# A change to a kernel

A Trainium2 kernel in Tile for eight cores. Each change is traced through the code before it is run; then its result is given, and at the end why.

## The inputs

From the reference program:

~~~python
kernel_name = 'mk_conv_seq_d4_conv_nchw256_d85dd5'
~~~

The reference program's inputs, by name, type and shape, before any split over the cores:

~~~text
x: bfloat16 [1, 256, 64, 64]
L0_conv_Wf: bfloat16 [256, 256]
L0_conv_Wg: bfloat16 [256, 256]
L0_conv_Wh: bfloat16 [256, 256]
L0_conv_Wv: bfloat16 [256, 256]
L0_conv_Wm: bfloat16 [256, 256]
L1_conv_wq: bfloat16 [32, 256]
L1_conv_bq: bfloat16 [32]
L1_conv_wk: bfloat16 [32, 256]
L1_conv_bk: bfloat16 [32]
L1_conv_wv: bfloat16 [256, 256]
L1_conv_bv: bfloat16 [256]
L1_conv_gamma: bfloat16 [1]
L2_conv_Wq: bfloat16 [256, 256]
L2_conv_bq: bfloat16 [256]
L2_conv_Wk: bfloat16 [256, 256]
L2_conv_bk: bfloat16 [256]
L2_conv_Wv: bfloat16 [256, 256]
L2_conv_bv: bfloat16 [256]
L2_conv_Wo: bfloat16 [256, 256]
L2_conv_bo: bfloat16 [256]
L3_conv_g_w: bfloat16 [128, 256]
L3_conv_g_b: bfloat16 [128]
L3_conv_theta_w: bfloat16 [128, 256]
L3_conv_theta_b: bfloat16 [128]
L3_conv_phi_w: bfloat16 [128, 256]
L3_conv_phi_b: bfloat16 [128]
L3_conv_W_w: bfloat16 [256, 128]
L3_conv_W_b: bfloat16 [256]
~~~

## The kernel

This version passes the check below.

~~~python
import concourse.bass as bass
from concourse import mybir
from concourse.kernels.custom_comms.mesh import tile_mesh_allgather_device, tile_mesh_alltoall_device
from concourse.masks import make_identity
AF = mybir.ActivationFunctionType
ALU = mybir.AluOpType
BF = mybir.dt.bfloat16
F32 = mybir.dt.float32
RG = [list(range(8))]
BANK = 2048
KEYS = [0, 1, 2, 3]
def input_shard_spec():
    return {}
class Acc:
    def __init__(self, total, make):
        self.tile = None
        self.total = total
        self.done = 0
        self.make = make
        self.group = None
def when_done(accs, fn):
    g = [len(accs), fn]
    for a in accs:
        a.group = g
def mix(a, b):
    t = [((i + 0.5) / len(a), 0, x) for i, x in enumerate(a)] + [((i + 0.5) / len(b), 1, x) for i, x in enumerate(b)]
    return [x for _, _, x in sorted(t, key=lambda y: y[:2])]
class Kern:
    def __init__(self, tc, ins, outs):
        self.tc, self.nc, self.ins, self.out = tc, tc.nc, ins, outs[0]
        self.queue = []
        self.pending = []
        self.par = 0
        self.posts = []
        self.fill = []
        self.sbanks = ((0, 3), (3, 3))
        self.n = 0
        self.kv = {}
    def name(self, s):
        self.n += 1
        return f"{s}{self.n}"
    def ps(self, bank, shape, dt=F32, nm="m"):
        return self.psum.tile(shape, dt, name=self.name(nm), offset=bank * BANK)
    def sb(self, shape, dt, nm):
        return self.const.tile(shape, dt, name=nm)
    def tmp(self, shape, dt, tag, bufs=2):
        return self.work.tile(shape, dt, name=self.name(tag), tag=tag, bufs=bufs)
    def unit(self, banks):
        nc = self.nc
        S = self.ps(self.sbanks[self.par][0], [128, len(banks) * 512], nm="S")
        self.par ^= 1
        runs = []
        for b, bank in enumerate(banks):
            i = 0
            while i < len(bank):
                j = i + 1
                while j < len(bank) and bank[j]["id"] == bank[i]["id"] and bank[j]["qc"] == bank[j - 1]["qc"] + 128:
                    j += 1
                runs.append((i, b, (j - i) * 128, bank[i]))
                i = j
        for i, b, n, pc in sorted(runs, key=lambda r: (r[0], r[1])):
            o = b * 512 + i * 128
            nc.tensor.matmul(S[:, o : o + n], pc["k"], pc["q"](pc["qc"], n), start=True, stop=True)
        used = sum(len(b) for b in banks) * 128
        P = self.tmp([128, 1536], BF, "P", 4)
        bias = banks[0][0].get("bias")
        if bias is None:
            nc.scalar.activation(P[:, :used], S[:, :used], AF.Exp)
        else:
            nc.scalar.activation(P[:, :used], S[:, :used], AF.Exp, bias=bias)
        self.pending.append([
            (P[:, b * 512 + i * 128 : b * 512 + i * 128 + 128], pc["pv"]) for b, bank in enumerate(banks) for i, pc in enumerate(bank)
        ])
        if len(self.pending) > 2:
            self.pv()
        if self.posts:
            self.posts[0][0] -= 1
            if self.posts[0][0] <= 0:
                self.posts.pop(0)[1]()
        elif self.fill:
            self.fill.pop(0)()
    def pv(self):
        for lhsT, (acc, (lo, hi), rhs) in self.pending.pop(0):
            if acc.tile is None:
                acc.tile = acc.make()
            acc.done += 1
            self.nc.tensor.matmul(acc.tile[:, lo:hi], lhsT, rhs, start=acc.done == 1, stop=acc.done == acc.total)
            if acc.done == acc.total and acc.group:
                acc.group[0] -= 1
                if acc.group[0] == 0:
                    acc.group[1]()
    def emit(self):
        n = self.sbanks[self.par][1]
        k = 1
        while k < min(n, len(self.queue)) and self.queue[k][0].get("bias") is self.queue[0][0].get("bias"):
            k += 1
        u, self.queue = self.queue[:k], self.queue[k:]
        self.unit(u)
    def attend(self, banks):
        self.queue += banks
        while len(self.queue) >= self.sbanks[self.par][1]:
            self.emit()
    def finish(self, accs):
        while any(a.done < a.total for a in accs):
            if self.queue:
                self.emit()
            else:
                self.pv()
    def step(self):
        if self.posts:
            self.posts.pop(0)[1]()
        elif self.queue:
            self.emit()
        else:
            self.pv()
    def need(self, layer, keys):
        for p in keys:
            while (layer, p) not in self.kv:
                self.step()
    def evac_T(self, srcs, dst, bank, rows=128, eng=None):
        nc = self.nc
        pt = self.ps(bank, [128, len(srcs), rows], BF, "pt")
        for i, s in enumerate(srcs):
            nc.tensor.transpose(pt[:, i, :], s, self.ident[:rows, :rows])
        if eng is nc.scalar:
            nc.scalar.copy(dst, pt[:])
        else:
            nc.vector.tensor_copy(dst, pt[:])
    def load_w(self, key, nm, eng=None):
        o, c = self.ins[key].shape
        P = min(o, 128)
        t = self.sb([P, max(1, o // 128), c], BF, nm + "_n")
        (eng or self.nc.sync).dma_start(t[:], self.ins[key][:, :].rearrange("(k p) c -> p k c", p=P))
        return t
    def wT(self, nat, nm, bank, eng=None):
        P, ko, c = nat.shape
        t = self.sb([128, c // 128, ko * P], BF, nm + "T")
        srcs = [nat[:, k, kc * 128 : (kc + 1) * 128] for kc in range(c // 128) for k in range(ko)]
        self.evac_T(srcs, t[:].rearrange("p a (k o) -> p (a k) o", k=ko), bank, P, eng)
        return t
    def col(self, key, nm, rep=1):
        nc = self.nc
        n = self.ins[key].shape[0]
        p = min(n, 128)
        raw = self.sb([p * rep, max(1, n // 128)], BF, nm + "_r")
        for r in range(rep):
            nc.sync.dma_start(raw[r * p : (r + 1) * p, :], self.ins[key][:].rearrange("(k p) -> p k", p=p))
        f = self.sb([p * rep, max(1, n // 128)], F32, nm)
        nc.vector.tensor_copy(f[:], raw[:])
        return f, raw
    def run(self):
        tc = self.tc
        with tc.sbuf_pool(name="const", bufs=1) as self.const, tc.sbuf_pool(name="work", bufs=2) as self.work, tc.psum_pool(
            name="ps", bufs=1
        ) as self.psum:
            with tc.manual_schedule(engines={mybir.EngineType.PE, mybir.EngineType.Activation}):
                self.body()
    def body(self):
        nc, ins = self.nc, self.ins
        sb = self.sb
        Wf = self.load_w("L0_conv_Wf", "Wf", nc.scalar)
        Wg = self.load_w("L0_conv_Wg", "Wg", nc.scalar)
        pid = nc.sync.partition_id()
        xf = ins["x"][0].rearrange("c h w -> c (h w)")
        xs = sb([128, 2, 16, 32], BF, "xs")
        for kc in range(2):
            v = xf[kc * 128 : (kc + 1) * 128, :].rearrange("c (nb n) -> c nb n", n=256)
            nc.sync.dma_start(xs[:, kc], v[:, :, bass.ds(pid * 32, 32)])
        Wh = self.load_w("L0_conv_Wh", "Wh")
        xo = sb([128, 2, 4, 128], BF, "xo")
        for kc in range(2):
            v = xf[kc * 128 : (kc + 1) * 128, :].rearrange("c (p m) -> c p m", p=4)
            nc.sync.dma_start(xo[:, kc], v[:, :, bass.ds(pid * 128, 128)])
        xo = xo[:].rearrange("c k p m -> c k (p m)")
        warm = sb([128, 512], BF, "warm")
        nc.vector.memset(warm[:].bitcast(F32), 0.0)
        self.ident = sb([128, 128], BF, "ident")
        make_identity(nc, self.ident[:])
        KZ = sb([128, 16, 256], BF, "KZ")
        QT = sb([128, 4, 8, 8, 16], BF, "QT")
        kzf = KZ[:].rearrange("p a b -> p (a b)").bitcast(F32)
        qzf = QT[:].rearrange("d p r o n -> d (p r o n)").bitcast(F32)
        nc.vector.memset(kzf[:, 0:512], 0.0)
        nc.vector.memset(qzf[:, 0:512], 0.0)
        nc.vector.memset(kzf[:, 512:2048], 0.0)
        nc.gpsimd.memset(qzf[:, 512:2048], 0.0)
        V0 = sb([128, 2, 16, 33], BF, "V0")
        nc.gpsimd.memset(V0[:, :, :, 32:33], 1.0)
        s0 = 32.0 ** -0.5
        def spin(n):
            pw = self.ps(5, [128, 512])
            for i in range(n):
                nc.tensor.matmul(pw[:], warm[:, 0:128], warm[:], start=True, stop=True)
        spin(4)
        WfT = self.wT(Wf, "Wf", 0, nc.scalar)
        WgT = self.wT(Wg, "Wg", 1)
        spin(5)
        def qproj(p, hf, bank, split=False):
            pq = self.ps(bank, [32, 16, 32])
            for nb in range(16):
                for kc in range(2):
                    o = p * 64 + hf * 32
                    nc.tensor.matmul(pq[:, nb], xs[:, kc, nb], WfT[:, kc, o : o + 32], start=kc == 0, stop=kc == 1)
            dst = QT[0:32, p, hf * 4 : hf * 4 + 4].rearrange("d r o n -> d (r o) n")
            src = pq[:].rearrange("d n x -> d x n")
            if split:
                nc.scalar.activation(dst[:, 0:16], src[:, 0:16], AF.Copy, scale=s0)
                nc.vector.tensor_scalar(dst[:, 16:32], src[:, 16:32], s0, None, ALU.mult)
            else:
                nc.vector.tensor_scalar(dst, src, s0, None, ALU.mult)
        def kproj(i, bank, split=False):
            pk = self.ps(bank, [32, 2, 256])
            for j in range(2):
                for kc in range(2):
                    nc.tensor.matmul(pk[:, j], xs[:, kc, 2 * i + j], WgT[:, kc, :], start=kc == 0, stop=kc == 1)
            dst = KZ[0:32, 2 * i : 2 * i + 2, :]
            if split:
                nc.scalar.copy(dst[:, 0], pk[:, 0])
                nc.vector.tensor_copy(dst[:, 1], pk[:, 1])
            else:
                nc.vector.tensor_copy(dst, pk[:])
        W = {}
        def vprep():
            W["h"] = self.wT(Wh, "Wh", 6)
        def vproj(oc, bank):
            pv = self.ps(bank, [128, 16, 32])
            for kc in range(2):
                nc.tensor.matmul(
                    pv[:].rearrange("o a b -> o (a b)"),
                    W["h"][:, kc, oc * 128 : (oc + 1) * 128],
                    xs[:, kc].rearrange("c a b -> c (a b)"),
                    start=kc == 0, stop=kc == 1,
                )
            nc.vector.tensor_copy(V0[:, oc, :, 0:32], pv[:])
        qproj(0, 0, 6, True)
        kproj(0, 7, True)
        vprep()
        def pre1():
            kproj(1, 7)
            vproj(0, 6)
        def pre2():
            kproj(2, 7)
            vproj(1, 6)
        stats = sb([128, 56], F32, "stats")
        wnat = {}
        for key, nm in (
            ("L0_conv_Wv", "Wv0"), ("L0_conv_Wm", "Wm0"), ("L1_conv_wq", "wq1"), ("L1_conv_wk", "wk1"), ("L1_conv_wv", "wv1"),
        ):
            wnat[nm] = self.load_w(key, nm)
        W["bk1"], _ = self.col("L1_conv_bk", "bk1", 4)
        bv1, _ = self.col("L1_conv_bv", "bv1")
        gr = sb([128, 1], BF, "gam_r")
        nc.sync.dma_start(gr[:], ins["L1_conv_gamma"][:].unsqueeze(0).broadcast_to([128, 1]))
        for key, nm in (
            ("L2_conv_Wq", "q2"), ("L2_conv_Wk", "k2"), ("L2_conv_Wv", "v2"), ("L2_conv_Wo", "o2"),
            ("L3_conv_theta_w", "t3"), ("L3_conv_phi_w", "p3"), ("L3_conv_g_w", "g3"), ("L3_conv_W_w", "w3"),
        ):
            wnat[nm] = self.load_w(key, nm)
        def prep_out0a():
            W["v0"] = self.wT(wnat["Wv0"], "Wv0", 7)
        def prep_out0b():
            t = sb([128, 2, 256], BF, "WvmT")
            pw = self.ps(7, [128, 2, 256])
            for hd in range(2):
                for m in range(2):
                    nc.tensor.matmul(pw[:, hd], wnat["Wm0"][:, m, hd * 128 : (hd + 1) * 128], W["v0"][:, m, :], start=m == 0, stop=m == 1)
            nc.vector.tensor_copy(t[:], pw[:])
            W["vm"] = t
        def rep4(nm, out):
            def f():
                t = self.wT(wnat[nm], nm, 7)
                r = sb([128, 2, 4, 32], BF, nm + "r")
                for i in range(4):
                    nc.vector.tensor_copy(r[:, :, i, :], t[:])
                W[out] = r
            return f
        def prep1b():
            gm = sb([128, 1], F32, "gam")
            nc.vector.tensor_copy(gm[:], gr[:])
            gbv = sb([128, 2], F32, "gbv")
            nc.vector.tensor_scalar(gbv[:], bv1[:], gm[:, 0:1], None, ALU.mult)
            W["gam"], W["gbv"] = gm, gbv
        def prepw(nm, out=None):
            def f():
                W[out or nm] = self.wT(wnat[nm], nm, 7)
            return f
        def bias_through(nm, wT, b, braw, n):
            pb = self.ps(7, [128, 2])
            for ch in range(2):
                for kc in range(n):
                    nc.tensor.matmul(pb[:, ch : ch + 1], wT[:, kc, ch * 128 : (ch + 1) * 128], braw[:, kc : kc + 1], start=kc == 0, stop=kc == n - 1)
            t = sb([128, 2], F32, nm)
            nc.vector.tensor_tensor(t[:], pb[:], b[:], ALU.add)
            return t
        def prep2():
            W["bq2"], _ = self.col("L2_conv_bq", "bq2")
            _, bvr = self.col("L2_conv_bv", "bv2")
            bo, _ = self.col("L2_conv_bo", "bo2")
            W["bo2"] = bias_through("bo2p", W["o2"], bo, bvr, 2)
        def prep3():
            W["bt3"], _ = self.col("L3_conv_theta_b", "bt3")
            _, bgr = self.col("L3_conv_g_b", "bg3")
            bw, _ = self.col("L3_conv_W_b", "bw3")
            W["bo3"] = bias_through("bo3p", W["w3"], bw, bgr, 1)
        self.fill = [pre1, pre2] + [lambda i=i: kproj(i, 7) for i in range(3, 8)] + [
            lambda: qproj(0, 1, 7),
            prep_out0a, prep_out0b, prep1b, rep4("wq1", "q1"), rep4("wk1", "k1"), prepw("wv1", "v1"),
            lambda: qproj(1, 0, 7), lambda: qproj(1, 1, 7),
            prepw("q2"), prepw("k2"), prepw("v2"),
            lambda: qproj(2, 0, 7), lambda: qproj(2, 1, 7),
            prepw("o2"), prep2, prepw("t3"), prepw("p3"), prepw("g3"), prepw("w3"), prep3,
            lambda: qproj(3, 0, 7), lambda: qproj(3, 1, 7),
        ]
        fills = {1: 16, 2: 21, 3: 30}
        nfill = len(self.fill)
        X = {i: sb([128, 2, 512], F32, f"X{i}") for i in (1, 2, 3)}
        XB = {i: sb([128, 2, 512], BF, f"XB{i}") for i in (1, 2, 3)}
        q1 = sb([128, 512], BF, "q1t")
        q2 = sb([128, 2, 512], BF, "q2t")
        q3 = sb([128, 512], BF, "q3t")
        kv = self.kv
        sh3 = sb([128, 1], F32, "sh3")
        nc.gpsimd.memset(sh3[:], -24.0)
        def gather(key, blocks, src, w):
            n = len(blocks)
            dst = sb([128, 8, n, w], BF, self.name("kv"))
            tile_mesh_allgather_device(
                self.tc, dst[:].rearrange("p r n w -> p r (n w)"), src[:].rearrange("p n w -> p (n w)"),
                "R p f -> S p R f", replica_groups=RG,
            )
            for i, p in enumerate(blocks):
                kv[key, p] = dst[:, :, i, :]
        def rng(blocks):
            return slice(blocks[0] * 128, blocks[-1] * 128 + 128)
        def proj1(p):
            xb, sl = XB[1], rng([p])
            src = sb([128, 1, 386], BF, f"kvs1_{p}")
            nc.gpsimd.memset(src[:, :, 384:386], 1.0)
            pp = self.ps(7, [128, 384])
            for kc in range(2):
                nc.tensor.matmul(pp[:, 0:128], W["q1"][:, kc].rearrange("c a b -> c (a b)"), xb[:, kc, sl], start=kc == 0, stop=kc == 1)
            for kc in range(2):
                nc.tensor.matmul(pp[:, 128:384], xb[:, kc, sl], W["v1"][:, kc, :], start=kc == 0, stop=kc == 1)
            nc.vector.tensor_copy(src[:, 0, 0:384], pp[:])
            gather(1, [p], src, 386)
        def projq1(p):
            sl = rng([p])
            pp = self.ps(7, [128, 128])
            for kc in range(2):
                nc.tensor.matmul(pp[:], W["k1"][:, kc].rearrange("c a b -> c (a b)"), XB[1][:, kc, sl], start=kc == 0, stop=kc == 1)
            nc.vector.tensor_scalar(q1[:, sl], pp[:], W["bk1"][:, 0:1], None, ALU.add)
            for ch in range(2):
                nc.vector.tensor_scalar(X[1][:, ch, sl], X[1][:, ch, sl], W["gbv"][:, ch : ch + 1], None, ALU.add)
        def proj2(p):
            sl, xb = rng([p]), XB[2]
            src = sb([128, 516], BF, self.name("kvs2_"))
            vv = src[:, 256:516].rearrange("p (h e) -> p h e", e=65)
            nc.gpsimd.memset(vv[:, :, 64:65], 1.0)
            pp = self.ps(7, [128, 512])
            for hp in range(2):
                for kc in range(2):
                    nc.tensor.matmul(pp[:, hp * 128 : hp * 128 + 128], W["k2"][:, kc, hp * 128 : hp * 128 + 128], xb[:, kc, sl], start=kc == 0, stop=kc == 1)
            for kc in range(2):
                nc.tensor.matmul(pp[:, 256:512], xb[:, kc, sl], W["v2"][:, kc, :], start=kc == 0, stop=kc == 1)
            nc.vector.tensor_copy(src[:, 0:256], pp[:, 0:256])
            nc.vector.tensor_copy(vv[:, :, 0:64], pp[:, 256:512].rearrange("p (h e) -> p h e", e=64))
            dst = sb([128, 8, 516], BF, f"kv2_{p}")
            tile_mesh_allgather_device(self.tc, dst[:], src[:], "R p f -> S p R f", replica_groups=RG)
            kv[2, p] = dst
        def projq2(blocks):
            nb, sl, xb = len(blocks), rng(blocks), XB[2]
            pp = self.ps(7, [128, 2, nb * 128])
            for ch in range(2):
                for kc in range(2):
                    nc.tensor.matmul(pp[:, ch], W["q2"][:, kc, ch * 128 : ch * 128 + 128], xb[:, kc, sl], start=kc == 0, stop=kc == 1)
            for ch in range(2):
                nc.vector.tensor_scalar(q2[:, ch, sl], pp[:, ch], W["bq2"][:, ch : ch + 1], 0.125, ALU.add, ALU.mult)
            for ch in range(2):
                nc.vector.tensor_scalar(X[2][:, ch, sl], X[2][:, ch, sl], W["bo2"][:, ch : ch + 1], None, ALU.add)
        def proj3(blocks):
            nb, sl, xb = len(blocks), rng(blocks), XB[3]
            src = sb([128, nb, 258], BF, self.name("kvs3_"))
            nc.gpsimd.memset(src[:, :, 256:258], 1.0)
            pp = self.ps(7, [128, 2, nb, 128])
            for kc in range(2):
                nc.tensor.matmul(pp[:, 0].rearrange("p n t -> p (n t)"), W["p3"][:, kc, :], xb[:, kc, sl], start=kc == 0, stop=kc == 1)
            for i, p in enumerate(blocks):
                for kc in range(2):
                    nc.tensor.matmul(pp[:, 1, i], xb[:, kc, rng([p])], W["g3"][:, kc, :], start=kc == 0, stop=kc == 1)
            nc.vector.tensor_copy(src[:, :, 0:256].rearrange("p n (a t) -> p a n t", a=2), pp[:])
            gather(3, blocks, src, 258)
        def projq3(blocks):
            nb, sl, xb = len(blocks), rng(blocks), XB[3]
            pp = self.ps(7, [128, nb * 128])
            for kc in range(2):
                nc.tensor.matmul(pp[:], W["t3"][:, kc, :], xb[:, kc, sl], start=kc == 0, stop=kc == 1)
            nc.vector.tensor_scalar(q3[:, sl], pp[:], W["bt3"][:, 0:1], None, ALU.add)
            for ch in range(2):
                nc.vector.tensor_scalar(X[3][:, ch, sl], X[3][:, ch, sl], W["bo3"][:, ch : ch + 1], None, ALU.add)
        def l0_banks(p, abank):
            acc = Acc(256, lambda: self.ps(abank, [128, 8 * 33], nm="acc"))
            banks = []
            for half in range(2):
                for nb in range(16):
                    for oc in range(2):
                        bank = []
                        for b in range(4):
                            r = half * 4 + b
                            bank.append(dict(
                                id=(nb, oc), k=KZ[:, nb, oc * 128 : oc * 128 + 128],
                                q=lambda c, n: QT[:, p].rearrange("d r o n -> d (r o n)")[:, c : c + n], qc=r * 128,
                                pv=(acc, (r * 33, r * 33 + 33), V0[:, oc, nb, :]),
                            ))
                        banks.append(bank)
            return acc, banks
        def l0_post(p, acc):
            sl = rng([p])
            zo = sb([128, 8, 32], BF, f"zo{p}")
            zT = sb([128, 2, 128], BF, f"zT{p}")
            def s0():
                av = acc.tile[:].rearrange("q (r e) -> q r e", e=33)
                st = stats[:, p * 8 : p * 8 + 8]
                nc.vector.tensor_copy(st, av[:, :, 32])
                rc = self.tmp([128, 8], F32, "rc")
                nc.vector.reciprocal(rc[:], st)
                z = sb([128, 8, 32], BF, f"z{p}")
                nc.vector.tensor_tensor(z[:], av[:, :, 0:32], rc[:].unsqueeze(2).broadcast_to([128, 8, 32]), ALU.mult)
                tile_mesh_alltoall_device(self.tc, zo[:], z[:], replica_groups=RG)
            def s1():
                zf = zo[:].rearrange("q r e -> q (r e)")
                self.evac_T([zf[:, 0:128], zf[:, 128:256]], zT[:], 7)
            def s2():
                pp = self.ps(7, [128, 2, 128])
                for ch in range(2):
                    for kc in range(2):
                        nc.tensor.matmul(pp[:, ch], W["vm"][:, kc, ch * 128 : ch * 128 + 128], zT[:, kc, :], start=kc == 0, stop=kc == 1)
                nc.vector.tensor_tensor(XB[1][:, :, sl], pp[:], xo[:, :, sl], ALU.add)
                nc.vector.tensor_tensor(X[1][:, :, sl], pp[:], xo[:, :, sl], ALU.add)
            s0()
            self.posts += [[3, s1], [1, s2], [1, lambda: proj1(p)], [1, lambda: projq1(p)]]
        def l1_acc(bank):
            return Acc(32, lambda: self.ps(bank, [128, 257], nm="acc"))
        def l1_banks(accs, keys):
            self.need(1, keys)
            pieces = [(p, r, qb) for p in keys for r in range(8) for qb in accs]
            banks = []
            for i in range(0, len(pieces), 4):
                j = len(banks) % 4
                bank = []
                for p, r, qb in pieces[i : i + 4]:
                    t = kv[1, p][:, r]
                    bank.append(dict(
                        id=(p, r), k=t[32 * j : 32 * j + 32, 0:128],
                        q=lambda c, n, j=j: q1[32 * j : 32 * j + 32, c : c + n], qc=qb * 128,
                        pv=(accs[qb], (0, 257), t[:, 128:385]),
                    ))
                banks.append(bank)
            return banks
        def l1_post(qb, acc):
            sl = rng([qb])
            on = sb([128, 256], BF, self.name("on1"))
            def s0():
                t = acc.tile
                st = stats[:, 32 + qb : 33 + qb]
                rc = self.tmp([128, 8], F32, "rc")
                nc.vector.tensor_copy(st, t[:, 256:257])
                nc.vector.reciprocal(rc[:, 0:1], st)
                nc.vector.tensor_scalar(on[:], t[:, 0:256], rc[:, 0:1], None, ALU.mult)
            def s1():
                pt = self.ps(7, [128, 2, 128], BF, "pt")
                for ch in range(2):
                    nc.tensor.transpose(pt[:, ch], on[:, ch * 128 : ch * 128 + 128], self.ident[:])
                nc.vector.scalar_tensor_tensor(XB[2][:, :, sl], pt[:], W["gam"][:, 0:1], X[1][:, :, sl], ALU.mult, ALU.add)
                nc.vector.scalar_tensor_tensor(X[2][:, :, sl], pt[:], W["gam"][:, 0:1], X[1][:, :, sl], ALU.mult, ALU.add)
            s0()
            self.posts += [[1, s1], [1, lambda: proj2(qb)], [1, lambda: projq2([qb])]]
        def l2_acc(bank):
            return Acc(128, lambda: self.ps(bank, [128, 260], nm="acc"))
        def l2_banks(acc, qb, keys):
            self.need(2, keys)
            banks = []
            for p in keys:
                for hp in range(2):
                    for g in range(2):
                        for hh in range(2):
                            bank = []
                            for r in range(g * 4, g * 4 + 4):
                                t = kv[2, p][:, r]
                                h = hp * 2 + hh
                                bank.append(dict(
                                    id=(hh, p, r), k=t[64 * hh : 64 * hh + 64, hp * 128 : hp * 128 + 128],
                                    q=lambda c, n, hh=hh, hp=hp: q2[64 * hh : 64 * hh + 64, hp, c : c + n], qc=qb * 128,
                                    pv=(acc, (h * 65, h * 65 + 65), t[:, 256 + h * 65 : 321 + h * 65]),
                                ))
                            banks.append(bank)
            return banks
        def l2_post(acc, qb):
            sl = rng([qb])
            on = sb([128, 4, 64], BF, f"on2_{qb}")
            oT = sb([128, 2, 128], BF, f"oT{qb}")
            def s0():
                av = acc.tile[:].rearrange("q (h e) -> q h e", e=65)
                st = stats[:, 36 + qb * 4 : 40 + qb * 4]
                nc.vector.tensor_copy(st, av[:, :, 64])
                rc = self.tmp([128, 8], F32, "rc")
                nc.vector.reciprocal(rc[:, 0:4], st)
                nc.vector.tensor_tensor(on[:], av[:, :, 0:64], rc[:, 0:4].unsqueeze(2).broadcast_to([128, 4, 64]), ALU.mult)
            def s1():
                of = on[:].rearrange("q h e -> q (h e)")
                self.evac_T([of[:, 0:128], of[:, 128:256]], oT[:], 7)
            def s2():
                pp = self.ps(7, [128, 2, 128])
                for ch in range(2):
                    for kc in range(2):
                        nc.tensor.matmul(pp[:, ch], W["o2"][:, kc, ch * 128 : ch * 128 + 128], oT[:, kc, :], start=kc == 0, stop=kc == 1)
                nc.vector.tensor_tensor(XB[3][:, :, sl], pp[:], X[2][:, :, sl], ALU.add)
                nc.vector.tensor_tensor(X[3][:, :, sl], pp[:], X[2][:, :, sl], ALU.add)
            s0()
            self.posts += [[1, s1], [1, s2], [1, lambda: proj3([qb])], [1, lambda: projq3([qb])]]
        def l3_acc(bank, nb):
            return Acc(nb * 32, lambda: self.ps(bank, [128, nb * 129], nm="acc"))
        def l3_banks(acc, blocks, keys):
            self.need(3, keys)
            pieces = []
            for p in keys:
                for r in range(8):
                    t = kv[3, p][:, r]
                    for i, qb in enumerate(blocks):
                        pieces.append(dict(
                            id=(p, r), k=t[:, 0:128], q=lambda c, m: q3[:, c : c + m], qc=qb * 128,
                            bias=sh3[:, 0:1], pv=(acc, (i * 129, i * 129 + 129), t[:, 128:257]),
                        ))
            return [pieces[i : i + 4] for i in range(0, len(pieces), 4)]
        def l3_post(acc, blocks):
            nb, sl = len(blocks), rng(blocks)
            n = nb * 128
            on = sb([128, nb, 128], BF, self.name("on3"))
            yT = sb([128, nb, 128], BF, self.name("yT"))
            def s0():
                av = acc.tile[:].rearrange("q (i e) -> q i e", e=129)
                st = stats[:, 52 + blocks[0] : 52 + blocks[0] + nb]
                nc.vector.tensor_copy(st, av[:, :, 128])
                rc = self.tmp([128, 8], F32, "rc")
                nc.vector.reciprocal(rc[:, 0:nb], st)
                nc.vector.tensor_tensor(on[:], av[:, :, 0:128], rc[:, 0:nb].unsqueeze(2).broadcast_to([128, nb, 128]), ALU.mult)
            def s1():
                self.evac_T([on[:, i] for i in range(nb)], yT[:], 7)
            def s2():
                pp = self.ps(7, [128, 2, n])
                for ch in range(2):
                    nc.tensor.matmul(pp[:, ch], W["w3"][:, 0, ch * 128 : ch * 128 + 128], yT[:].rearrange("p i t -> p (i t)"), start=True, stop=True)
                of = self.out[0].rearrange("c h w -> c (h w)")
                for ch in range(2):
                    for i, p in enumerate(blocks):
                        xc = sb([128, 128], BF, self.name("xc"))
                        nc.vector.tensor_tensor(xc[:], pp[:, ch, i * 128 : i * 128 + 128], X[3][:, ch, rng([p])], ALU.add)
                        xg = sb([128, 8, 128], BF, self.name("xg"))
                        tile_mesh_allgather_device(self.tc, xg[:], xc[:], "R p f -> S p R f", replica_groups=RG)
                        nc.sync.dma_start(of[ch * 128 : ch * 128 + 128, p * 1024 : p * 1024 + 1024], xg[:].rearrange("p r f -> p (r f)"))
            s0()
            self.posts += [[1, s1], [1, s2]]
        L0 = {}
        for p in range(3):
            acc, banks = l0_banks(p, 6)
            when_done([acc], lambda p=p, acc=acc: l0_post(p, acc))
            self.attend(banks)
            while nfill - len(self.fill) < fills[p + 1]:
                self.fill.pop(0)()
        while self.queue:
            self.emit()
        self.sbanks = ((0, 2), (2, 2))
        acc, banks = l0_banks(3, 4)
        when_done([acc], lambda acc=acc: l0_post(3, acc))
        a = {0: l1_acc(5), 1: l1_acc(6), 2: l1_acc(4), 3: l1_acc(5)}
        for qb in range(4):
            when_done([a[qb]], lambda qb=qb: l1_post(qb, a[qb]))
        pick = lambda *q: {i: a[i] for i in q}
        self.attend(banks[:16])
        b01 = l1_banks(pick(0, 1), [0, 1])
        self.attend(mix(banks[16:], b01[:4]))
        self.finish([acc])
        self.attend(b01[4:])
        self.attend(l1_banks(pick(0, 1), [2]))
        self.attend(l1_banks(pick(2), [0, 1, 2]))
        for qb in range(3):
            self.attend(l1_banks(pick(qb), [3]))
        self.attend(l1_banks(pick(3), KEYS))
        c = {0: l2_acc(6), 1: l2_acc(5), 2: l2_acc(6), 3: l2_acc(5)}
        for qb in range(4):
            when_done([c[qb]], lambda qb=qb: l2_post(c[qb], qb))
        self.finish([a[3]])
        while self.queue:
            self.emit()
        self.sbanks = ((0, 3), (3, 2))
        self.par = 0
        for keys in ([0], [1], [2]):
            self.attend(l2_banks(c[0], 0, keys))
        self.attend(l2_banks(c[1], 1, [0, 1, 2]))
        self.attend(l2_banks(c[0], 0, [3]))
        self.attend(l2_banks(c[1], 1, [3]))
        self.attend(l2_banks(c[2], 2, KEYS))
        c01, c2, c3 = l3_acc(6, 2), l3_acc(5, 1), l3_acc(6, 1)
        for acc, bl in ((c01, [0, 1]), (c2, [2]), (c3, [3])):
            when_done([acc], lambda acc=acc, bl=bl: l3_post(acc, bl))
        last = l2_banks(c[3], 3, KEYS)
        self.attend(last[:8])
        self.attend(mix(last[8:], l3_banks(c01, [0, 1], [0, 1])))
        self.finish([c[3]])
        self.attend(l3_banks(c01, [0, 1], [2]))
        self.attend(l3_banks(c2, [2], [0, 1, 2]))
        self.attend(l3_banks(c01, [0, 1], [3]))
        self.attend(l3_banks(c2, [2], [3]))
        self.attend(l3_banks(c3, [3], KEYS))
        self.finish([c3])
        while self.posts:
            self.step()
def kernel(tc, ins, outs):
    Kern(tc, ins, outs).run()
~~~

## The check

Each version is built for the chip and then run in the instruction-level simulator with its race detector on. The run must end, and the outputs must be finite and agree with the reference within bounds. A version can fail by a data race, a semaphore race, a deadlock, NaN or inf, wrong values, a read of memory that it has not written, or a refusal by the build. The simulator fills memory that was never written with NaN and refuses most reads of bytes that still belong to an earlier tile. Tile gives a tile its slot at its first write; tiles of one tag take their slots in the order in which the code first writes them, while other ready work may be reordered; a deadlock over slots is found when the kernel is built.

## Change 1, to the kernel above

~~~diff
--- before.py
+++ after.py
@@ -36,6 +36,7 @@
         self.sbanks = ((0, 3), (3, 3))
         self.n = 0
         self.kv = {}
+        self.misc = 7
     def name(self, s):
         self.n += 1
         return f"{s}{self.n}"
@@ -145,15 +146,17 @@
         raw = self.sb([p * rep, max(1, n // 128)], BF, nm + "_r")
         for r in range(rep):
             nc.sync.dma_start(raw[r * p : (r + 1) * p, :], self.ins[key][:].rearrange("(k p) -> p k", p=p))
-        f = self.sb([p * rep, max(1, n // 128)], F32, nm)
-        nc.vector.tensor_copy(f[:], raw[:])
-        return f, raw
+        def f32():
+            f = self.sb([p * rep, max(1, n // 128)], F32, nm)
+            nc.vector.tensor_copy(f[:], raw[:])
+            return f
+        return raw, f32
     def run(self):
         tc = self.tc
         with tc.sbuf_pool(name="const", bufs=1) as self.const, tc.sbuf_pool(name="work", bufs=2) as self.work, tc.psum_pool(
             name="ps", bufs=1
         ) as self.psum:
-            with tc.manual_schedule(engines={mybir.EngineType.PE, mybir.EngineType.Activation}):
+            with tc.manual_schedule(engines={mybir.EngineType.PE, mybir.EngineType.Activation, mybir.EngineType.DVE}):
                 self.body()
     def body(self):
         nc, ins = self.nc, self.ins
@@ -195,33 +198,39 @@
         WfT = self.wT(Wf, "Wf", 0, nc.scalar)
         WgT = self.wT(Wg, "Wg", 1)
         spin(5)
-        def qproj(p, hf, bank, split=False):
-            pq = self.ps(bank, [32, 16, 32])
-            for nb in range(16):
+        def qproj(p, bank=None):
+            pq = self.ps(bank or self.misc, [128, 4, 64])
+            for g in range(4):
                 for kc in range(2):
-                    o = p * 64 + hf * 32
-                    nc.tensor.matmul(pq[:, nb], xs[:, kc, nb], WfT[:, kc, o : o + 32], start=kc == 0, stop=kc == 1)
-            dst = QT[0:32, p, hf * 4 : hf * 4 + 4].rearrange("d r o n -> d (r o) n")
-            src = pq[:].rearrange("d n x -> d x n")
-            if split:
-                nc.scalar.activation(dst[:, 0:16], src[:, 0:16], AF.Copy, scale=s0)
-                nc.vector.tensor_scalar(dst[:, 16:32], src[:, 16:32], s0, None, ALU.mult)
+                    nc.tensor.matmul(pq[:, g], xs[:, kc, 4 * g : 4 * g + 4, :], WfT[:, kc, p * 64 : p * 64 + 64], start=kc == 0, stop=kc == 1)
+            return pq
+        def qevac(p, pq, j, hf, eng):
+            dst = QT[0:32, p].rearrange("d r o (g j) -> d j (r o) g", j=4)[:, j]
+            src = pq[32 * j : 32 * j + 32].rearrange("d g x -> d x g")
+            if hf is not None:
+                dst, src = dst[:, hf * 32 : hf * 32 + 32], src[:, hf * 32 : hf * 32 + 32]
+            if eng is nc.scalar:
+                nc.scalar.activation(dst, src, AF.Copy, scale=s0)
             else:
                 nc.vector.tensor_scalar(dst, src, s0, None, ALU.mult)
-        def kproj(i, bank, split=False):
-            pk = self.ps(bank, [32, 2, 256])
-            for j in range(2):
-                for kc in range(2):
-                    nc.tensor.matmul(pk[:, j], xs[:, kc, 2 * i + j], WgT[:, kc, :], start=kc == 0, stop=kc == 1)
-            dst = KZ[0:32, 2 * i : 2 * i + 2, :]
-            if split:
-                nc.scalar.copy(dst[:, 0], pk[:, 0])
-                nc.vector.tensor_copy(dst[:, 1], pk[:, 1])
+        def qfull(p):
+            pq = qproj(p)
+            for j in range(4):
+                qevac(p, pq, j, None, nc.vector)
+        def kproj(g, bank=None):
+            pk = self.ps(bank or self.misc, [128, 256])
+            for kc in range(2):
+                nc.tensor.matmul(pk[:], xs[:, kc, 4 * g : 4 * g + 4, :], WgT[:, kc, :], start=kc == 0, stop=kc == 1)
+            return pk
+        def kevac(g, pk, j, eng):
+            dst, src = KZ[0:32, 4 * g + j, :], pk[32 * j : 32 * j + 32, :]
+            if eng is nc.scalar:
+                nc.scalar.copy(dst, src)
             else:
-                nc.vector.tensor_copy(dst, pk[:])
+                nc.vector.tensor_copy(dst, src)
         W = {}
         def vprep():
-            W["h"] = self.wT(Wh, "Wh", 6)
+            W["h"] = self.wT(Wh, "Wh", 7)
         def vproj(oc, bank):
             pv = self.ps(bank, [128, 16, 32])
             for kc in range(2):
@@ -232,23 +241,33 @@
                     start=kc == 0, stop=kc == 1,
                 )
             nc.vector.tensor_copy(V0[:, oc, :, 0:32], pv[:])
-        qproj(0, 0, 6, True)
-        kproj(0, 7, True)
-        vprep()
+        pq = qproj(0, 6)
+        pk = kproj(0, 7)
+        for j in range(4):
+            qevac(0, pq, j, 0, nc.scalar if j < 2 else nc.vector)
+        kevac(0, pk, 0, nc.scalar)
+        kevac(0, pk, 1, nc.vector)
+        def pre0():
+            kevac(0, pk, 2, nc.vector)
+            kevac(0, pk, 3, nc.vector)
+            for j in range(4):
+                qevac(0, pq, j, 1, nc.vector)
+            vprep()
         def pre1():
-            kproj(1, 7)
-            vproj(0, 6)
-        def pre2():
-            kproj(2, 7)
-            vproj(1, 6)
+            vproj(0, 7)
+            vproj(1, 7)
+        def kmore(g):
+            pk = kproj(g, 7)
+            for j in range(4):
+                kevac(g, pk, j, nc.vector)
         stats = sb([128, 56], F32, "stats")
         wnat = {}
         for key, nm in (
             ("L0_conv_Wv", "Wv0"), ("L0_conv_Wm", "Wm0"), ("L1_conv_wq", "wq1"), ("L1_conv_wk", "wk1"), ("L1_conv_wv", "wv1"),
         ):
             wnat[nm] = self.load_w(key, nm)
-        W["bk1"], _ = self.col("L1_conv_bk", "bk1", 4)
-        bv1, _ = self.col("L1_conv_bv", "bv1")
+        bk1 = self.col("L1_conv_bk", "bk1", 4)
+        bv1 = self.col("L1_conv_bv", "bv1")
         gr = sb([128, 1], BF, "gam_r")
         nc.sync.dma_start(gr[:], ins["L1_conv_gamma"][:].unsqueeze(0).broadcast_to([128, 1]))
         for key, nm in (
@@ -257,10 +276,10 @@
         ):
             wnat[nm] = self.load_w(key, nm)
         def prep_out0a():
-            W["v0"] = self.wT(wnat["Wv0"], "Wv0", 7)
+            W["v0"] = self.wT(wnat["Wv0"], "Wv0", self.misc)
         def prep_out0b():
             t = sb([128, 2, 256], BF, "WvmT")
-            pw = self.ps(7, [128, 2, 256])
+            pw = self.ps(self.misc, [128, 2, 256])
             for hd in range(2):
                 for m in range(2):
                     nc.tensor.matmul(pw[:, hd], wnat["Wm0"][:, m, hd * 128 : (hd + 1) * 128], W["v0"][:, m, :], start=m == 0, stop=m == 1)
@@ -268,24 +287,28 @@
             W["vm"] = t
         def rep4(nm, out):
             def f():
-                t = self.wT(wnat[nm], nm, 7)
+                t = self.wT(wnat[nm], nm, self.misc)
                 r = sb([128, 2, 4, 32], BF, nm + "r")
                 for i in range(4):
                     nc.vector.tensor_copy(r[:, :, i, :], t[:])
                 W[out] = r
             return f
+        cols = {k: self.col(*a) for k, a in dict(
+            bq2=("L2_conv_bq", "bq2"), bv2=("L2_conv_bv", "bv2"), bo2=("L2_conv_bo", "bo2"),
+            bt3=("L3_conv_theta_b", "bt3"), bg3=("L3_conv_g_b", "bg3"), bw3=("L3_conv_W_b", "bw3"),
+        ).items()}
         def prep1b():
             gm = sb([128, 1], F32, "gam")
             nc.vector.tensor_copy(gm[:], gr[:])
             gbv = sb([128, 2], F32, "gbv")
-            nc.vector.tensor_scalar(gbv[:], bv1[:], gm[:, 0:1], None, ALU.mult)
-            W["gam"], W["gbv"] = gm, gbv
+            nc.vector.tensor_scalar(gbv[:], bv1[0][:], gm[:, 0:1], None, ALU.mult)
+            W["gam"], W["gbv"], W["bk1"] = gm, gbv, bk1[1]()
         def prepw(nm, out=None):
             def f():
-                W[out or nm] = self.wT(wnat[nm], nm, 7)
+                W[out or nm] = self.wT(wnat[nm], nm, self.misc)
             return f
         def bias_through(nm, wT, b, braw, n):
-            pb = self.ps(7, [128, 2])
+            pb = self.ps(self.misc, [128, 2])
             for ch in range(2):
                 for kc in range(n):
                     nc.tensor.matmul(pb[:, ch : ch + 1], wT[:, kc, ch * 128 : (ch + 1) * 128], braw[:, kc : kc + 1], start=kc == 0, stop=kc == n - 1)
@@ -293,25 +316,18 @@
             nc.vector.tensor_tensor(t[:], pb[:], b[:], ALU.add)
             return t
         def prep2():
-            W["bq2"], _ = self.col("L2_conv_bq", "bq2")
-            _, bvr = self.col("L2_conv_bv", "bv2")
-            bo, _ = self.col("L2_conv_bo", "bo2")
-            W["bo2"] = bias_through("bo2p", W["o2"], bo, bvr, 2)
+            W["bq2"] = cols["bq2"][1]()
+            W["bo2"] = bias_through("bo2p", W["o2"], cols["bo2"][1](), cols["bv2"][0], 2)
         def prep3():
-            W["bt3"], _ = self.col("L3_conv_theta_b", "bt3")
-            _, bgr = self.col("L3_conv_g_b", "bg3")
-            bw, _ = self.col("L3_conv_W_b", "bw3")
-            W["bo3"] = bias_through("bo3p", W["w3"], bw, bgr, 1)
-        self.fill = [pre1, pre2] + [lambda i=i: kproj(i, 7) for i in range(3, 8)] + [
-            lambda: qproj(0, 1, 7),
-            prep_out0a, prep_out0b, prep1b, rep4("wq1", "q1"), rep4("wk1", "k1"), prepw("wv1", "v1"),
-            lambda: qproj(1, 0, 7), lambda: qproj(1, 1, 7),
-            prepw("q2"), prepw("k2"), prepw("v2"),
-            lambda: qproj(2, 0, 7), lambda: qproj(2, 1, 7),
-            prepw("o2"), prep2, prepw("t3"), prepw("p3"), prepw("g3"), prepw("w3"), prep3,
-            lambda: qproj(3, 0, 7), lambda: qproj(3, 1, 7),
+            W["bt3"] = cols["bt3"][1]()
+            W["bo3"] = bias_through("bo3p", W["w3"], cols["bw3"][1](), cols["bg3"][0], 1)
+        self.fill = [
+            pre0, lambda: kmore(1), pre1, lambda: kmore(2), lambda: None, lambda: kmore(3), lambda: None,
+            prep_out0a, prep_out0b, prep1b, rep4("wq1", "q1"), rep4("wk1", "k1"), prepw("wv1", "v1"), lambda: qfull(1),
+            prepw("q2"), prepw("k2"), prepw("v2"), lambda: qfull(2),
+            prepw("o2"), prep2, prepw("t3"), prepw("p3"), prepw("g3"), prepw("w3"), prep3, lambda: qfull(3),
         ]
-        fills = {1: 16, 2: 21, 3: 30}
+        fills = {1: 14, 2: 18, 3: 26}
         nfill = len(self.fill)
         X = {i: sb([128, 2, 512], F32, f"X{i}") for i in (1, 2, 3)}
         XB = {i: sb([128, 2, 512], BF, f"XB{i}") for i in (1, 2, 3)}
@@ -336,7 +352,7 @@
             xb, sl = XB[1], rng([p])
             src = sb([128, 1, 386], BF, f"kvs1_{p}")
             nc.gpsimd.memset(src[:, :, 384:386], 1.0)
-            pp = self.ps(7, [128, 384])
+            pp = self.ps(self.misc, [128, 384])
             for kc in range(2):
                 nc.tensor.matmul(pp[:, 0:128], W["q1"][:, kc].rearrange("c a b -> c (a b)"), xb[:, kc, sl], start=kc == 0, stop=kc == 1)
             for kc in range(2):
@@ -345,7 +361,7 @@
             gather(1, [p], src, 386)
         def projq1(p):
             sl = rng([p])
-            pp = self.ps(7, [128, 128])
+            pp = self.ps(self.misc, [128, 128])
             for kc in range(2):
                 nc.tensor.matmul(pp[:], W["k1"][:, kc].rearrange("c a b -> c (a b)"), XB[1][:, kc, sl], start=kc == 0, stop=kc == 1)
             nc.vector.tensor_scalar(q1[:, sl], pp[:], W["bk1"][:, 0:1], None, ALU.add)
@@ -356,7 +372,7 @@
             src = sb([128, 516], BF, self.name("kvs2_"))
             vv = src[:, 256:516].rearrange("p (h e) -> p h e", e=65)
             nc.gpsimd.memset(vv[:, :, 64:65], 1.0)
-            pp = self.ps(7, [128, 512])
+            pp = self.ps(self.misc, [128, 512])
             for hp in range(2):
                 for kc in range(2):
                     nc.tensor.matmul(pp[:, hp * 128 : hp * 128 + 128], W["k2"][:, kc, hp * 128 : hp * 128 + 128], xb[:, kc, sl], start=kc == 0, stop=kc == 1)
@@ -369,7 +385,7 @@
             kv[2, p] = dst
         def projq2(blocks):
             nb, sl, xb = len(blocks), rng(blocks), XB[2]
-            pp = self.ps(7, [128, 2, nb * 128])
+            pp = self.ps(self.misc, [128, 2, nb * 128])
             for ch in range(2):
                 for kc in range(2):
                     nc.tensor.matmul(pp[:, ch], W["q2"][:, kc, ch * 128 : ch * 128 + 128], xb[:, kc, sl], start=kc == 0, stop=kc == 1)
@@ -381,7 +397,7 @@
             nb, sl, xb = len(blocks), rng(blocks), XB[3]
             src = sb([128, nb, 258], BF, self.name("kvs3_"))
             nc.gpsimd.memset(src[:, :, 256:258], 1.0)
-            pp = self.ps(7, [128, 2, nb, 128])
+            pp = self.ps(self.misc, [128, 2, nb, 128])
             for kc in range(2):
                 nc.tensor.matmul(pp[:, 0].rearrange("p n t -> p (n t)"), W["p3"][:, kc, :], xb[:, kc, sl], start=kc == 0, stop=kc == 1)
             for i, p in enumerate(blocks):
@@ -391,14 +407,18 @@
             gather(3, blocks, src, 258)
         def projq3(blocks):
             nb, sl, xb = len(blocks), rng(blocks), XB[3]
-            pp = self.ps(7, [128, nb * 128])
+            pp = self.ps(self.misc, [128, nb * 128])
             for kc in range(2):
                 nc.tensor.matmul(pp[:], W["t3"][:, kc, :], xb[:, kc, sl], start=kc == 0, stop=kc == 1)
             nc.vector.tensor_scalar(q3[:, sl], pp[:], W["bt3"][:, 0:1], None, ALU.add)
             for ch in range(2):
                 nc.vector.tensor_scalar(X[3][:, ch, sl], X[3][:, ch, sl], W["bo3"][:, ch : ch + 1], None, ALU.add)
         def l0_banks(p, abank):
-            acc = Acc(256, lambda: self.ps(abank, [128, 8 * 33], nm="acc"))
+            def make():
+                if p < 3:
+                    self.misc = 13 - abank
+                return self.ps(abank, [128, 8 * 33], nm="acc")
+            acc = Acc(256, make)
             banks = []
             for half in range(2):
                 for nb in range(16):
@@ -420,17 +440,17 @@
             def s0():
                 av = acc.tile[:].rearrange("q (r e) -> q r e", e=33)
                 st = stats[:, p * 8 : p * 8 + 8]
-                nc.vector.tensor_copy(st, av[:, :, 32])
                 rc = self.tmp([128, 8], F32, "rc")
-                nc.vector.reciprocal(rc[:], st)
+                nc.vector.reciprocal(rc[:], av[:, :, 32])
                 z = sb([128, 8, 32], BF, f"z{p}")
                 nc.vector.tensor_tensor(z[:], av[:, :, 0:32], rc[:].unsqueeze(2).broadcast_to([128, 8, 32]), ALU.mult)
+                nc.vector.tensor_copy(st, rc[:])
                 tile_mesh_alltoall_device(self.tc, zo[:], z[:], replica_groups=RG)
             def s1():
                 zf = zo[:].rearrange("q r e -> q (r e)")
-                self.evac_T([zf[:, 0:128], zf[:, 128:256]], zT[:], 7)
+                self.evac_T([zf[:, 0:128], zf[:, 128:256]], zT[:], self.misc)
             def s2():
-                pp = self.ps(7, [128, 2, 128])
+                pp = self.ps(self.misc, [128, 2, 128])
                 for ch in range(2):
                     for kc in range(2):
                         nc.tensor.matmul(pp[:, ch], W["vm"][:, kc, ch * 128 : ch * 128 + 128], zT[:, kc, :], start=kc == 0, stop=kc == 1)
@@ -463,11 +483,11 @@
                 t = acc.tile
                 st = stats[:, 32 + qb : 33 + qb]
                 rc = self.tmp([128, 8], F32, "rc")
-                nc.vector.tensor_copy(st, t[:, 256:257])
-                nc.vector.reciprocal(rc[:, 0:1], st)
+                nc.vector.reciprocal(rc[:, 0:1], t[:, 256:257])
                 nc.vector.tensor_scalar(on[:], t[:, 0:256], rc[:, 0:1], None, ALU.mult)
+                nc.vector.tensor_copy(st, rc[:, 0:1])
             def s1():
-                pt = self.ps(7, [128, 2, 128], BF, "pt")
+                pt = self.ps(self.misc, [128, 2, 128], BF, "pt")
                 for ch in range(2):
                     nc.tensor.transpose(pt[:, ch], on[:, ch * 128 : ch * 128 + 128], self.ident[:])
                 nc.vector.scalar_tensor_tensor(XB[2][:, :, sl], pt[:], W["gam"][:, 0:1], X[1][:, :, sl], ALU.mult, ALU.add)
@@ -501,15 +521,15 @@
             def s0():
                 av = acc.tile[:].rearrange("q (h e) -> q h e", e=65)
                 st = stats[:, 36 + qb * 4 : 40 + qb * 4]
-                nc.vector.tensor_copy(st, av[:, :, 64])
                 rc = self.tmp([128, 8], F32, "rc")
-                nc.vector.reciprocal(rc[:, 0:4], st)
+                nc.vector.reciprocal(rc[:, 0:4], av[:, :, 64])
                 nc.vector.tensor_tensor(on[:], av[:, :, 0:64], rc[:, 0:4].unsqueeze(2).broadcast_to([128, 4, 64]), ALU.mult)
+                nc.vector.tensor_copy(st, rc[:, 0:4])
             def s1():
                 of = on[:].rearrange("q h e -> q (h e)")
-                self.evac_T([of[:, 0:128], of[:, 128:256]], oT[:], 7)
+                self.evac_T([of[:, 0:128], of[:, 128:256]], oT[:], self.misc)
             def s2():
-                pp = self.ps(7, [128, 2, 128])
+                pp = self.ps(self.misc, [128, 2, 128])
                 for ch in range(2):
                     for kc in range(2):
                         nc.tensor.matmul(pp[:, ch], W["o2"][:, kc, ch * 128 : ch * 128 + 128], oT[:, kc, :], start=kc == 0, stop=kc == 1)
@@ -539,29 +559,35 @@
             def s0():
                 av = acc.tile[:].rearrange("q (i e) -> q i e", e=129)
                 st = stats[:, 52 + blocks[0] : 52 + blocks[0] + nb]
-                nc.vector.tensor_copy(st, av[:, :, 128])
                 rc = self.tmp([128, 8], F32, "rc")
-                nc.vector.reciprocal(rc[:, 0:nb], st)
+                nc.vector.reciprocal(rc[:, 0:nb], av[:, :, 128])
                 nc.vector.tensor_tensor(on[:], av[:, :, 0:128], rc[:, 0:nb].unsqueeze(2).broadcast_to([128, nb, 128]), ALU.mult)
+                nc.vector.tensor_copy(st, rc[:, 0:nb])
             def s1():
-                self.evac_T([on[:, i] for i in range(nb)], yT[:], 7)
+                self.evac_T([on[:, i] for i in range(nb)], yT[:], self.misc)
             def s2():
-                pp = self.ps(7, [128, 2, n])
+                pp = self.ps(self.misc, [128, 2, n])
                 for ch in range(2):
                     nc.tensor.matmul(pp[:, ch], W["w3"][:, 0, ch * 128 : ch * 128 + 128], yT[:].rearrange("p i t -> p (i t)"), start=True, stop=True)
                 of = self.out[0].rearrange("c h w -> c (h w)")
-                for ch in range(2):
-                    for i, p in enumerate(blocks):
+                parts = []
+                for i, p in enumerate(blocks):
+                    for ch in range(2):
                         xc = sb([128, 128], BF, self.name("xc"))
                         nc.vector.tensor_tensor(xc[:], pp[:, ch, i * 128 : i * 128 + 128], X[3][:, ch, rng([p])], ALU.add)
-                        xg = sb([128, 8, 128], BF, self.name("xg"))
-                        tile_mesh_allgather_device(self.tc, xg[:], xc[:], "R p f -> S p R f", replica_groups=RG)
-                        nc.sync.dma_start(of[ch * 128 : ch * 128 + 128, p * 1024 : p * 1024 + 1024], xg[:].rearrange("p r f -> p (r f)"))
+                        parts.append((sb([128, 8, 128], BF, self.name("xg")), xc, ch, p))
+                with self.tc.collective(replica_groups=RG, shared_outs=[g[:] for g, _, _, _ in parts], sems=len(parts)) as cc:
+                    for sem, (g, xc, _, _) in zip(cc.sems, parts):
+                        cc.remote_dma_broadcast_einops(g[:], xc[:], remote_sem=sem, repeat="R p f -> S p R f")
+                    for sem, (g, xc, ch, p) in zip(cc.sems, parts):
+                        cc.wait_inc(sem, 16, acquire=[g[:]])
+                for g, _, ch, p in parts:
+                    nc.sync.dma_start(of[ch * 128 : ch * 128 + 128, p * 1024 : p * 1024 + 1024], g[:].rearrange("p r f -> p (r f)"))
             s0()
             self.posts += [[1, s1], [1, s2]]
         L0 = {}
         for p in range(3):
-            acc, banks = l0_banks(p, 6)
+            acc, banks = l0_banks(p, (6, 7, 6)[p])
             when_done([acc], lambda p=p, acc=acc: l0_post(p, acc))
             self.attend(banks)
             while nfill - len(self.fill) < fills[p + 1]:
~~~

### Trace

1. The diff, hunk by hunk.
 - `self.misc = 7`: a movable scratch PSUM bank.
 - `col` returns `(raw, f32)`. The fp32 cast is deferred.
 - `manual_schedule` gains DVE.
 - `qproj`/`qevac`/`qfull`: `pq` is [128, 4, 64] fp32 (1 KiB), evacuated per 32-partition quadrant into `QT`.
 - `kproj`/`kevac`/`kmore`: `pk` is [128, 256] fp32 (1 KiB), into `KZ`.
 - `vprep` moves to bank 7. `pre0` is new, `pre1` now holds both `vproj` calls, and `pre2` is gone.
 - Bias columns are loaded early through `cols`; `W["bk1"]` is set in `prep1b`.
 - `self.fill` is rebuilt with 26 entries; `fills` becomes 14, 18, 26.
 - Many `ps(7, …)` become `ps(self.misc, …)`; `make` sets `misc = 13 - abank`; the accumulator banks are 6, 7, 6.
 - Every `s0` takes the reciprocal straight from PSUM and writes `st` afterwards.
 - The last `s2` replaces the helper gathers with one `tc.collective` block.

2. Query projection layout. For g, the stationary operand `xs[:, kc, 4 * g : 4 * g + 4, :]` is 128 columns, so output partition is 32j + n for block nb = 4g + j. The moving operand is 64 columns of `WfT`. `qevac` reads `pq[32 * j : 32 * j + 32]` as "d x g" and writes `QT[0:32, p]` as "d j (r o) g" at j. With r stride 128 and o stride 16, (r o) merges to 64 steps of 16, and g steps by 4. Element (nb = 4g + j, x) lands where the old code put it. Both shapes are [32, 64, 4], or [32, 32, 4] for a half. The output is one bank or less, and VectorE and ScalarE may read PSUM. The layout holds.

3. Key projection layout. `pk[32j : 32j+32]` goes to `KZ[0:32, 4 * g + j, :]`, shape [32, 256] on both sides. Groups 0 to 3 cover blocks 0 to 15. Rows 32 to 127 keep the zeros of the memsets. This also holds.

4. Are `KZ` blocks written before the unit that reads them? Banks run nb·2 + oc and `sbanks` takes three per unit. Unit 0 reads nb 0, 0, 1, which the two `kevac` calls before the loop wrote. The first fill, `pre0`, writes nb 2 and 3; unit 1 reads 1, 2, 2. The second fill, `kmore(1)`, writes 4 to 7; unit 2 reads 3, 3, 4. `kmore(2)` is the fourth fill, after unit 3 (4, 5, 5), and first matters at bank 16, in unit 5. `kmore(3)` is the sixth, after unit 5; nb 12 is bank 24, unit 8. All are in time. `QT` half 0 is filled up front and half 1 in `pre0`, long before bank 32.

5. Are `V0` values written before the first `pv`? Earlier, `pre1` (after unit 0) wrote oc 0 and `pre2` (after unit 1) wrote oc 1. The new list begins `pre0, lambda: kmore(1), pre1`. Inside `unit` the order is: scores, exponent, `self.pending.append`, then `if len(self.pending) > 2: self.pv()`, and only after that `self.fill.pop(0)()`.
 - Unit 0: pending 1, no `pv`; fill 1 is `pre0`, which makes `W["h"]` but no `V0`.
 - Unit 1: pending 2, no `pv`; fill 2 is `kmore(1)`.
 - Unit 2: pending 3, so `pv` runs now; fill 3, `pre1`, follows it.
 That `pv` pops unit 0: its first entries use `V0[:, 0, 0, :]`, then `V0[:, 1, 0, :]` and `V0[:, 0, 1, :]`.

6. Could some other line have filled those columns? `V0` is allocated in `const`, under its own name. The only other writer is `nc.gpsimd.memset(V0[:, :, :, 32:33], 1.0)`, which covers column 32. Columns 0 to 31 are written only by `nc.vector.tensor_copy(V0[:, oc, :, 0:32], pv[:])` in `vproj`, called only from `pre1`. No posts exist at that time to shift the fills, and the forced fill loop comes after `attend(banks)`. So the matmul with `rhs` [128, 33] reads 32 columns per partition that nothing has written.

7. Could scheduling put `vproj` ahead of that read? Tile follows the code's order for dependencies: the later copy into `V0` becomes a write after a read and must wait for the matmul. PE is in `manual_schedule`, as before, and DVE now is too. No order brings the values in first. Even without the NaN fill, accumulator 0 would take garbage for its first twelve pieces. The suspicion stands and is certain.

8. Bank rotation. For p = 0, `make` gives 13 − 6 = 7; p = 1 holds bank 7 and sets misc 6; p = 2 holds 6 and sets misc 7. For p = 3, `if p < 3` leaves 7 while the accumulator is in bank 4 and scores use 0 to 3. Does `pq` in bank 6 collide with accumulator 0? Its last reads are in `pre0`, traced before unit 2 makes the accumulator. Bank 7 carries `pk` until `pre0` evacuates j = 2, 3, before `vprep` takes it. Bank 6 passes to misc only after `l0_post(0)`'s `s0` has been traced. No live overlap appears.

9. Late preparations. `qfull(1)` is entry 14, `qfull(2)` entry 18, `qfull(3)` entry 26, matching `fills`. `prep1b` is entry 10, so `W["bk1"]` exists before `projq1`. `cols` is defined before the `prep2` and `prep3` that read it, and each tuple index picks raw or the cast properly.

10. The reciprocals take one PSUM input and write SBUF fp32, which VectorE may do. `st` is written from `rc` and read nowhere. The `tc.collective` block's builder rules lie in lines not printed; nothing is concluded from it, and it comes long after the first attention units.

11. Ranking. The certain fault is step 5's: the third unit's `pv` reads `V0` columns 0 to 31 one fill too early, on every schedule. The NaN fill would also spread through the accumulator, but the cause met first is the read of never-written memory. The version should fail there.

Verdict before the run: it reads memory that it has not written, or goes out of bounds (chance of passing: 4 in 100).

### Result

The version read memory that it had not written, or went out of bounds.

~~~text
concourse.bass_interp.WorkerFailure: Worker process crashed during simulation: 1 (exit code 1), 2 (exit code 1), 3 (exit code 1), 4 (exit code 1), 5 (exit code 1), 6 (exit code 1), 7 (exit code 1), 8 (exit code 1)
Worker 1 raised RuntimeError: Attempt to read data for sbuf tensor V0_132 (id: 15) accessed memory that's partially uninitialized
(The other workers' errors are in this exception's `raised`, and on stderr.)
~~~

## Trying a fix

Step 5 found it: `V0_132` is `V0`, whose columns 0 to 31 the third unit's `pv` reads before `pre1`, the third fill. Both `vproj` calls must precede unit 2; so must `kmore(1)`, which supplies block 4, so a plain swap fails and the second fill takes both.

~~~diff
--- before.py
+++ after.py
@@ -323,5 +323,5 @@
             W["bo3"] = bias_through("bo3p", W["w3"], cols["bw3"][1](), cols["bg3"][0], 1)
         self.fill = [
-            pre0, lambda: kmore(1), pre1, lambda: kmore(2), lambda: None, lambda: kmore(3), lambda: None,
+            pre0, lambda: (kmore(1), pre1()), lambda: None, lambda: kmore(2), lambda: None, lambda: kmore(3), lambda: None,
             prep_out0a, prep_out0b, prep1b, rep4("wq1", "q1"), rep4("wk1", "k1"), prepw("wv1", "v1"), lambda: qfull(1),
             prepw("q2"), prepw("k2"), prepw("v2"), lambda: qfull(2),
~~~

The second fill now writes `KZ` blocks 4 to 7 and all of `V0` columns 0 to 31 before unit 2. The empty third entry keeps 26 fills and the thresholds 14, 18, 26. Its three PSUM tiles follow each other in bank 7, each after the previous evacuation, so no slot cycle arises. The remaining risk is a later fault, chiefly in the final collective block, which the early stop hid. Chance of passing: 85 in 100.

The patched version passed the check.

The run confirms that filling `V0` in the second fill cures the read, with nothing hidden behind it in the simulator; the patched version was not run on a chip. The forecast's later fault did not appear. "Both `vproj` calls must precede unit 2" is too strong: they must precede the `pv` inside unit 2, whose scores read no `V0`. The patch gives up the spread of `kmore(1)` and `pre1` over two fills; the third is empty.

## Why change 1 failed

The rule comes from the code's order: a write traced after a read cannot feed it, since dependencies follow that order and the later write waits for the read. In the first kernel `pre1` and `pre2` were the first two fills, after units 0 and 1, so both `vproj` calls preceded unit 2's `pv`.

A chip would be harmed as well: by the code, accumulator 0 would add 12 products with leftover SBUF bytes (not run).

The trace in hindsight. Step 5 decided it, by placing the `pv` of unit 2 before `pre1`; steps 6 and 7 excluded another writer and a saving reorder. Recounted: 3 banks of 4 pieces make the twelve; `qfull` stands at entries 14, 18 and 26; banks 16 and 24 fall in units 5 and 8. The result settles the `V0` doubt. Step 10 left the `tc.collective` block open as resting on lines not printed; the patched version does not alter that block, and its passing run covers it in the simulator only. No second fault was named, and none showed.

To carry over. When fills in a software-pipelined loop are reordered or merged, count by unit whether each fill runs before the first consumer of what it writes, delayed or not, remembering that here `pv` comes ahead of the fill inside the same `unit` call.
